# A change to a kernel

A Trainium2 kernel in raw Bass. Each change is traced through the code before it is run; then its result is given, and at the end why.

## The inputs

From the reference program:

~~~python
kernel_name = 'mk_xattn_ffn_d2_seqx_r4_06b957'
~~~

The reference program's inputs, by name, type and shape:

~~~text
x: float32 [4, 512, 512]
fside_BxS2xS2_0: float32 [4, 512, 512]
ctx_1024: float32 [4, 512, 256]
L0_ffn_lut: float32 [16]
L0_ffn_gate_idx: int32 [1376, 512]
L0_ffn_up_idx: int32 [1376, 512]
L0_ffn_down_idx: int32 [512, 1376]
L1_xattn_in_proj_w: float32 [512, 256]
L1_xattn_conv_w: float32 [512, 1, 4]
L1_xattn_conv_b: float32 [512]
L1_xattn_x_proj_w: float32 [48, 512]
L1_xattn_dt_proj_w: float32 [512, 16]
L1_xattn_dt_proj_b: float32 [512]
L1_xattn_A_log: float32 [512, 16]
L1_xattn_D: float32 [512]
L1_ffn_gate_w: float32 [512, 32]
L1_ffn_w_gate: float32 [32, 512, 192]
L1_ffn_w_up: float32 [32, 512, 192]
L1_ffn_w_down: float32 [32, 192, 512]
~~~

## The kernel

This version passes the check below. Parts that the changes do not touch are left out, as marked.

~~~python
import math
from contextlib import ExitStack
import concourse.bass as bass
from concourse import mybir
P = 128
F32 = mybir.dt.float32
F32R = mybir.dt.float32r
BF16 = mybir.dt.bfloat16
I32 = mybir.dt.int32
U32 = mybir.dt.uint32
ALU = mybir.AluOpType
ACT = mybir.ActivationFunctionType
AX_X = mybir.AxisListType.X
NB, S, D = 4, 512, 512
DC = D // P
TT = S // P
DM = 256
MC = DM // P
NST = 16
RANK = 16
XD = RANK + 2 * NST
INTER = 1376
CH = -(-INTER // P)
# ... lines 24 to 26 left out
PITCH = 560
NOBODY = 65536
class Link:
    def __init__(self, eng, sem, base=0):
        self.eng, self.sem, self.base, self.n = eng, sem, base, 0
    def __call__(self, ins):
        ins.then_inc(self.sem, 1)
        self.n += 1
        self.eng.wait_ge(self.sem, self.base + self.n)
START = 4
def need(eng, sem, n, more=0):
# ... lines 38 to 53 left out
def fill(eng, s, zero, i, n, filled):
    eng.dma_start(s["XG"][0:XROWS, :].rearrange("(p r) n -> p r n", p=P)[:, bass.ds(i, n), :],
                  zero[:, :].unsqueeze(1).to_broadcast([P, n, PITCH])).then_inc(filled, 16)
# ... lines 57 to 59 left out
GU = 256
PAIRS = 8
ROWS_H = P // 2
WHALVES = 2 * CH
SLOTS = PAIRS * WHALVES
# ... lines 65 to 70 stand in the diff
AFTER = ({"x_cols": 4, "w_cols": 4, "x_rows": 4, "w_rows": 4, "w_max": 0, "x_back": 3, "w_scale": 0, "w_back": 3,
# ... lines 72 to 110 left out
        return self.readers[self.first[n, stage] + pairs_of(n, stage) - 1][1]
# ... lines 112 to 123 stand in the diff
        eps = sb("eps_col", [P, 1], F32)
        power = sb("power", [P, TT], F32)
        half = sb("half", [P, DC], F32)
        zero = sb("zero", [P, TT], F32)
# ... lines 128 to 136 stand in the diff
        lutlo = sb("lutlo", [P, PAIRS], F32R)
# ... lines 138 to 170 stand in the diff
        nmr = sb("nmr", [P, TT], F32)
# ... lines 172 to 175 left out
        sc = sb("sc", [P, 2, DC], F32)
# ... lines 177 to 182 stand in the diff
        lut_in = sem("lut_in")
# ... lines 184 to 186 left out
        x_in = [sem(f"x_in{q}") for q in range(2)]
        w_in = sem("w_in")
        c_in = sem("c_in")
        pool_made = sem("pool_made")
        pool_link = sem("pool_link")
# ... lines 192 to 210 left out
        bc_out = sem("bc_out")
        u_out = sem("u_out")
        dt_out = sem("dt_out")
# ... lines 214 to 223 left out
        dg_ready = sem("dg_ready")
# ... lines 225 to 231 stand in the diff
            return Q[:, 2 * (use % 2):2 * (use % 2) + 2, :]
        def chunks(n):
            return DC if n % 2 == 0 else GU // P
# ... lines 235 to 238 left out
        def _(sp):
# ... lines 240 to 246 left out
            def store_w(h):
                i, k = divmod(h, 2)
                sp.wait_ge(evicted, 3 * h + 3)
                for q in range(2):
                    sp.dma_start(s["W"][i][k * ROWS_H:(k + 1) * ROWS_H, q * WCH:(q + 1) * WCH],
                                 wst[q * ROWS_H:(q + 1) * ROWS_H, h % 2, :, :].rearrange("p a n -> p (a n)").bitcast(F32)
                                 ).then_inc(w_out[h % 2], 16)
# ... lines 254 to 260 stand in the diff
                sp.dma_start(wt[:, :, :], d["fw"][b].rearrange("(t p) n -> p t n", p=P)).then_inc(w_in, 16)
            def load_c(b):
                if b > 0:
                    sp.wait_ge(pair_full, uses(2 * b - 1, "w_cols")[-1] + 1)
                sp.dma_start(ct[:, :, :], d["ctx"][b].rearrange("(t p) n -> p t n", p=P)).then_inc(c_in, 16)
            def load_ctx(b):
                if b > 0:
                    sp.wait_ge(in_ready, DC * b)
# ... lines 269 to 275 stand in the diff
            def store_dt(b):
                sp.wait_ge(du_ready, 2 * b + 2)
                sp.dma_start(s["DT"][b], v[:, :, :]).then_inc(dt_out, 16)
                sp.dma_start(s["DU"][b], w1[:, :, :]).then_inc(dt_out, 16)
            sp.dma_start(lut[:, :, :].rearrange("p j k -> p (j k)"), d["lut"].rearrange("(a n) -> a n", a=1).to_broadcast([P, 16])).then_inc(lut_in, 16)
            load_idx(0)
            load_x(0)
            load_w(0)
            load_idx(1)
# ... lines 285 to 293 stand in the diff
                    store_w(t // PAIRS - 1)
# ... lines 295 to 300 left out
                if o == 9 and b > 0 and b + 1 < NB:
                    load_x(b + 1)
                if po == 18 and pb + 1 < NB:
                    load_ctx(pb + 1)
                if po == 22 and pb < NB:
# ... lines 306 to 315 stand in the diff
            nc.gpsimd.memset(zeros[:, 0:D], 0.0).then_inc(pool_made, 1)
            nc.gpsimd.memset(zeros[:, D:D + 1].bitcast(I32), NOBODY).then_inc(pool_made, 1)
            nc.gpsimd.memset(zeros[:, D + 1:PITCH], 0.0).then_inc(pool_made, 1)
            nc.gpsimd.memset(ident[:, :], 0.0).then_inc(pool_made, 1)
            nc.gpsimd.memset(ident2[:, :], 0.0).then_inc(pool_made, 1)
            nc.gpsimd.iota(kcoli[:, :], pattern=[[2, PAIRS]], base=0, channel_multiplier=0).then_inc(pool_made, 1)
            pool.wait_ge(pool_made, 6)
            nc.gpsimd.affine_select(out=ident[:, :], in_=ident[:, :], compare_op=ALU.not_equal, fill=1.0, base=0,
                                    pattern=[[-1, P]], channel_multiplier=1).then_inc(pool_made, 1)
            nc.gpsimd.affine_select(out=ident2[:, :], in_=ident2[:, :], compare_op=ALU.not_equal, fill=1.0, base=0,
                                    pattern=[[-1, ROWS_H]], channel_multiplier=1).then_inc(pool_made, 1)
            pool.wait_ge(pool_made, 8)
            nc.gpsimd.affine_select(out=ident2[:, :], in_=ident2[:, :], compare_op=ALU.not_equal, fill=1.0, base=-ROWS_H,
                                    pattern=[[-1, ROWS_H]], channel_multiplier=1).then_inc(pool_made, 1)
            for m, x in ((ones, 1.0), (eps, EPS), (power, -0.5), (half, 0.5), (zero, 0.0), (magic, MAGIC), (away, -MAGIC),
                         (one, 1.0)):
                nc.gpsimd.memset(m[:, :], x).then_inc(pool_made, 1)
# ... lines 333 to 479 left out
        def _(act):
            act.dma_start(inT[:, :, :], d["inT"].rearrange("(k p) n -> p k n", p=P)).then_inc(small_in, 16)
# ... lines 482 to 486 left out
            act.wait_ge(pool_made, 17)
# ... lines 488 to 494 stand in the diff
                if h > 1:
                    act.wait_ge(w_out[h % 2], 32 * (h // 2))
                for n in range(3):
                    nc.scalar.activation(wst[:, h % 2, n, :], L[:, n, :], ACT.Copy).then_inc(evicted, 1)
# ... lines 499 to 507 left out
            def silu_of_conv(b, m):
                k = DC * b + m
                act.wait_ge(conv_ready, k + 1)
                if b > 0:
                    act.wait_ge(u_out, 16 * b)
# ... lines 513 to 576 left out
            def quantise(n, stage, q, r):
                W = chunks(n) * P
                per = 2 * D // W
                for i, use in enumerate(uses(n, stage)):
                    act.wait_ge(inv_ready, inv_count(n, q) - pairs_of(n, stage) + i + 1)
                    rows = pair(use).rearrange("p a n -> p (a n)")
                    for k in range(per):
                        t = per * i + k
                        last = nc.scalar.activation(r[:, t, 0:W], rows[:, k * W:(k + 1) * W], ACT.Identity,
                                                    bias=magic[:, :], scale=inv[:, q, t:t + 1])
                    last.then_inc(by["act"], 1)
            def whole(n, stage, xT):
                for i, use in enumerate(uses(n, stage)):
                    act.wait_ge(pair_full, use + 1)
                    nc.scalar.activation(xT[:, 2 * i:2 * i + 2, :], pair(use), ACT.Identity,
                                         bias=away[:, :]).then_inc(by["act"], 1)
            normalise(0)
            for n in range(LINEARS):
# ... lines 595 to 610 left out
                nc.scalar.activation(wscB[:, :], pair(use)[:, 0, :], ACT.Copy).then_inc(by["act"], 1)
                whole(n, "w_back", wqT)
                aside(after["w_back"])
                if lin == 0:
                    act.wait_ge(by["dve"], uses.read(n, "product"))
                    nc.scalar.activation(sg[:, :, :], h[:, :, 0:GU], ACT.Silu).then_inc(silu_ready, 1)
# ... lines 617 to 619 left out
            act.wait_ge(bc_out, 16 * NB)
        @block.vector
        def _(dve):
            link = Link(dve, dve_link)
            dve.wait_ge(pool_made, 17)
# ... lines 625 to 631 stand in the diff
                last.then_inc(var_ready, 1)
            def one_hot(t):
                h, j = divmod(t, PAIRS)
# ... lines 635 to 721 left out
            for n in range(LINEARS):
# ... lines 723 to 745 left out
                for i, use in enumerate(uses(n, "product")):
                    dve.wait_ge(pair_full, use + 1)
                    for t in range(2):
                        last = nc.vector.scalar_tensor_tensor(out=h[:, 2 * i + t, :], in0=pair(use)[:, t, :],
                                                              scalar=xsc[:, 0, 2 * i + t:2 * i + t + 1], in1=wscB[:, :],
                                                              op0=ALU.mult, op1=ALU.mult)
                    last.then_inc(by["dve"], 1)
                dve.wait_ge(by["dve"], uses.read(n, "product"))
                if lin == 0:
                    aside(2)
                    dve.wait_ge(silu_ready, b + 1)
# ... lines 757 to 763 stand in the diff
UNITS = GROUPS * DC
HALF = S // 2
HT = TT // 2
HALVES = 2 * CH
# ... lines 768 to 773 left out
STBUF = 3
HBUF = 4
HN = NG // 2
E_N = 32
# ... lines 778 to 781 left out
CAP = 2 * (NB * S * TOP // E_N)
STRIDE = CAP + 4
# ... lines 784 to 787 left out
EW = DC * GUC
RW = EW + 2 * D
# ... lines 790 to 803 left out
FIRST_BYTE = 16512
LAST_BYTE = 229344
class Place:
    def __init__(self, nc, prefix, first, end):
        self.nc, self.prefix, self.at, self.end = nc, prefix, first, end
    def __call__(self, name, shape, dt):
        size = math.prod(shape[1:]) * (2 if dt == BF16 else 4)
        h = self.nc.alloc_sbuf_tensor_at(self.prefix + name, shape, dt, offset=self.at)
        self.at += -(-size // 32) * 32
        assert self.at <= self.end, (name, self.at, self.end)
        return h
# ... lines 815 to 820 left out
def downs_of_slot(g):
    l = g % UNITS
    if l == Z_SLOT - 1:
# ... lines 824 to 830 stand in the diff
        sems, over_sems = [], []
        def sem(name):
            sems.append(ctx.enter_context(nc.semaphore("late_" + name)))
            return sems[-1]
        def over_sem(name):
            over_sems.append(ctx.enter_context(nc.semaphore("over_" + name)))
            return over_sems[-1]
        ident_at = FIRST_BYTE
        state_at = ident_at + 2048
        weight_at = state_at + 94208
# ... lines 841 to 846 stand in the diff
# ... lines 847 to 850 left out
        stats = few("stats", [P, 3, TT, 6], F32)
        mv = few("mv", [P, 3, TT, 2], F32)
        rstd = few("rstd", [P, 3, TT], F32)
        nmr = few("nmr", [P, 3, TT], F32)
        sb = Place(nc, "mix_", state_at, weight_at)
        Bb = sb("Bb", [P, GROUPS, NG, S], F32)
        Cb = sb("Cb", [P, GROUPS, NG, S], F32)
        th = sb("th", [P, 2, HALF], F32)
        hf = sb("hf", [P, 2, HALF], F32)
        st = sb("st", [P, STBUF, NG, S], F32)
        sb = Place(nc, "moe_", state_at, weight_at)
        XB = sb("XB", [P, TILES, PITCH], F32)
# ... lines 863 to 865 left out
        sb = Place(nc, "moe_", state_at + TILES * PITCH * 4, weight_at)
        rT = sb("rT", [P, 2, DC, S], F32)
        sb = Place(nc, "mix_", weight_at, half_at)
# ... lines 869 to 872 left out
        sb = Place(nc, "moe_", weight_at, half_at)
        whi = sb("whi", [P, 2, RW], F32R)
        wlo = sb("wlo", [P, 2, RW], F32R)
        sb = Place(nc, "mix_", half_at, row_at)
        hhi = sb("hhi", [P, HBUF, HALF], F32R)
        hlo = sb("hlo", [P, HBUF, HALF], F32R)
        dt = sb("dt", [P, 2, S], F32)
        du = sb("du", [P, 2, S], F32)
        u = sb("u", [P, 2, S], F32)
        sb = Place(nc, "moe_", half_at, row_at)
        rows_in = sb("xt", [P, RING, D], F32)
        ha = sb("ha", [P, 2, HALF_U], F32)
        hc = sb("hc", [P, 2, HALF_U], F32)
        sb = Place(nc, "mix_", row_at, LAST_BYTE)
        xn = sb("xn", [P, TT, D], F32)
        y = sb("y", [P, 2, TT, D], F32)
        xt = sb("xt", [P, 2, TT, D], F32)
        x2 = sb("x2", [P, TT, D], F32)
        sb = Place(nc, "moe_", row_at, small_at)
        ahi = sb("ahi", [P, 2, UNIT], F32R)
        alo = sb("alo", [P, 2, UNIT], F32R)
        chl = sb("chl", [P, 2, UNIT], F32R)
        sb = Place(nc, "moe_", small_at, small_at + 16384)
        onesb = sb("onesb", [P, P], BF16)
        tri = sb("tri", [P, P], BF16)
        last_rowi = sb("last_rowi", [P, E_N], I32)
        last_row = sb("last_row", [P, E_N], F32)
        gw = sb("gw", [P, DC, E_N], F32)
# ... lines 901 to 913 left out
        sb = Place(nc, "moe_", small_at + 16384, LAST_BYTE)
        ys = sb("ys", [P, YBUF, D], F32)
        sb = Place(nc, "moe_", state_at, state_at + TILES * PITCH * 4)
# ... lines 917 to 928 left out
        const_in = sem("const_in")
        pool_made = sem("pool_made")
        a_made = sem("a_made")
        x_in = [sem(f"x_in{i}") for i in range(2)]
        dt_du_in = [sem(f"dt_du_in{i}") for i in range(2)]
        u_in = [sem(f"u_in{i}") for i in range(2)]
        b_in = [sem(f"b_in{i}") for i in range(GROUPS)]
# ... lines 936 to 941 left out
        pool_link = sem("pool_link")
# ... lines 943 to 953 left out
        dbu_ready = sem("dbu_ready")
        scanned = sem("scanned")
        prod_ready = sem("prod_ready")
        unit_done = sem("unit_done")
# ... lines 958 to 964 left out
# ... lines 965 to 972 stand in the diff
# ... lines 973 to 1022 left out
        block = ctx.enter_context(nc.Block())
        part = [slice(0, EW // 2), slice(EW // 2, EW), slice(EW, RW)]
# ... lines 1025 to 1030 stand in the diff
            return len(range(q, n, YBUF)) - stored(q, n)
        def row_of(n):
            e, j = divmod(n, NT)
            return e * STRIDE + P * j, TILE_ROWS[j]
        def more_than_unit(eng):
            _, loaded = nc.values_load_multi_w_load_instructions(flag[0:1, bass.ds(0, 1), 0:1], engines=[eng.engine])
            return loaded[0].with_bounds(min_val=0, max_val=NB * S)
        def all_out(eng, n):
            for q in range(YBUF):
                if n <= LATE_TILES:
                    eng.wait_ge(y_stored[q], 16 * stored(q, n))
                elif added(q, n):
                    eng.wait_ge(y_added[q], 16 * added(q, n))
# ... lines 1044 to 1049 left out
        def _(sp):
            def load_column(b, c):
                k = DC * b + c
                n = k // 2
                if n > 0:
                    sp.wait_ge(da_ready, GROUPS * NG * (k - 1))
                sp.dma_start(dt[:, k % 2, :], s["DT"][b][:, c, :]).then_inc(dt_du_in[k % 2], 16)
                if n > 0:
                    sp.wait_ge(dbu_ready, GROUPS * (k - 1))
                sp.dma_start(du[:, k % 2, :], s["DU"][b][:, c, :]).then_inc(dt_du_in[k % 2], 16)
            def load_u(b, c):
                k = DC * b + c
                if k > 1:
                    sp.wait_ge(unit_done, GROUPS * (k - 1))
                sp.dma_start(u[:, k % 2, :], s["U"][b][:, c, :]).then_inc(u_in[k % 2], 16)
            def load_b(b, q):
                if b > 0:
                    sp.wait_ge(dbu_ready, UNITS * (b - 1) + GROUPS * (DC - 1) + q + 1)
                sp.dma_start(Bb[:, q, :, :], s["BC"][b][NG * q:NG * q + NG, :].unsqueeze(0).to_broadcast([P, NG, S])
                             ).then_inc(b_in[q], 16)
            def load_c(b, q):
                if b > 0:
                    sp.wait_ge(prod_ready, 2 * (UNITS * (b - 1) + GROUPS * (DC - 1) + q + 1))
                sp.dma_start(Cb[:, q, :, :],
                             s["BC"][b][NST + NG * q:NST + NG * q + NG, :].unsqueeze(0).to_broadcast([P, NG, S])
                             ).then_inc(c_in[q], 16)
# ... lines 1076 to 1081 stand in the diff
                    for q in range(2):
                        sp.wait_ge(w_out[q], 32 * (j + 1))
                if j >= UPBUF:
                    sp.wait_ge(gu_ready, 2 * (j - UPBUF) + 2)
                sp.dma_start(wup[:, j % UPBUF, :, :].bitcast(F32),
                             s["W"][j % CH].rearrange("p (v n) -> p v n", v=2)[:, :, 0:UPW]).then_inc(up_in[j % UPBUF], 16)
            def load_down(j):
                if j < CH:
                    for q in range(2):
                        sp.wait_ge(w_out[q], 32 * (j + 1))
                if j >= DNBUF:
                    sp.wait_ge(half_done, 2 * (j - DNBUF) + 2)
                sp.dma_start(wdn[:, j % DNBUF, :, :].bitcast(F32),
                             s["W"][j % CH].rearrange("p (v n) -> p v n", v=2)[:, :, UPW:WCH]).then_inc(dn_in[j % DNBUF], 16)
# ... lines 1096 to 1098 left out
            def store_xn(b):
                sp.wait_ge(norm_ready[2], TT * b + TT)
# ... lines 1101 to 1116 stand in the diff
            load_down(1)
            load_column(0, 1)
# ... lines 1119 to 1193 left out
            for b in range(NB - 1):
                sp.wait_ge(dbu_ready, ALL - NB + b + 2)
                sp.wait_ge(xn_out, 16 * b + 16)
# ... lines 1197 to 1203 stand in the diff
            sp.wait_ge(half_done, NB * HALVES)
# ... lines 1205 to 1236 left out
            sp.wait_ge(filled, 16 * (FILLS + 2))
            all_out(sp, NT * E_N)
            sp.wait_ge(late_added, 16 * LATE_TILES)
# ... lines 1240 to 1245 stand in the diff
            nc.gpsimd.memset(ident[:, :], 0.0).then_inc(pool_made, 1)
# ... lines 1247 to 1266 stand in the diff
                link(nc.gpsimd.tensor_tensor(rstd[:, w, :], rstd[:, w, :], power[:, :], ALU.pow))
                link(nc.gpsimd.tensor_tensor(nmr[:, w, :], mv[:, w, :, 0], rstd[:, w, :], ALU.mult))
                nc.gpsimd.tensor_tensor(nmr[:, w, :], zero[:, :], nmr[:, w, :], ALU.subtract).then_inc(rstd_ready[w], 1)
            def last_scale(w, p):
# ... lines 1271 to 1274 left out
                nc.gpsimd.tensor_tensor(nmr[:, w, own], nmr[:, w, own], rstd[:, w, own], ALU.mult).then_inc(rstd_ready[w], 1)
            def z_by_tanh(b, t):
                pool.wait_ge(tz_ready, TT * b + t + 1)
                tz = xt[:, b % 2, t, :]
# ... lines 1279 to 1290 stand in the diff
                                        oob_is_err=False).then_inc(sent[k], 16)
# ... lines 1292 to 1300 left out
            def add_result(e, j):
# ... lines 1302 to 1304 left out
                pool.indirect_dma_start(out=out_rows,
                                        out_offset=bass.IndirectOffsetOnAxis(ap=meta[0:rows, e % MBUF, j, 0:1].bitcast(U32), axis=0),
                                        in_=ys[0:rows, n % YBUF, :], in_offset=None, bounds_check=NB * S - 1,
                                        oob_is_err=False, compute_op=ALU.add).then_inc(y_added[n % YBUF], 16)
            def add_late(i):
# ... lines 1310 to 1314 left out
                pool.indirect_dma_start(out=s["LS"],
# ... lines 1316 to 1322 stand in the diff
                    scale_and_shift(0, b)
                if l == 3 and b > 0:
                    scale_and_shift(1, b - 1)
                if g < ALL - 1:
                    inputs_product(g + 1)
# ... lines 1328 to 1334 left out
            pool.wait_ge(prod_ready, 2 * ALL)
            nc.gpsimd.iota(XB[:, :, D:D + 1].bitcast(I32), pattern=[[P, TILES], [1, 1]], base=0,
                           channel_multiplier=1).then_inc(ids_made, 1)
            nc.gpsimd.memset(XB[:, :, D + META:PITCH], 0.0).then_inc(ids_made, 1)
# ... lines 1339 to 1381 left out
        def _(pe):
# ... lines 1383 to 1469 left out
            def choice_transposes(b, t):
# ... lines 1471 to 1482 left out
                    last = nc.tensor.transpose(stage[:, c * P:(c + 1) * P], XB[:, n, c * P:(c + 1) * P], ident[:, :])
# ... lines 1484 to 1490 stand in the diff
                if b > 1 and t == 0:
                    pe.wait_ge(yz_ready, NB)
                pe.wait_ge(rT_copied, TT * b + t + 1)
                for c in range(DC):
                    last = nc.tensor.matmul(choice_bank(b, 0, t, t + 1), rT[:, b % 2, c, t * P:(t + 1) * P], gw[:, c, :],
# ... lines 1496 to 1498 left out
            def transposes_and_logits(b):
                for t in range(TT + 1):
                    if t < TT:
                        choice_transposes(b, t)
                    if t > 0:
# ... lines 1504 to 1510 stand in the diff
                                     mask[:, i, :].unsqueeze(1).to_broadcast([P, TT, E_N]), start=(i == 0), stop=False)
                pe.wait_ge(mask_ready, b + 1)
                for t in range(TT - 1):
                    nc.tensor.matmul(choice_bank(b, 1, t + 1, TT), onesb[:, :],
                                     mask[:, b * TT + t, :].unsqueeze(1).to_broadcast([P, TT - 1 - t, E_N]),
# ... lines 1516 to 1589 left out
            def tile_down(e, j):
# ... lines 1591 to 1604 left out
                w1, w2 = slice(EW, EW + D), slice(EW + D, RW)
# ... lines 1606 to 1638 left out
            with pe.If(n > UNIT):
                pe.wait_ge(ys_ready, NT * E_N)
                with pe.Fori(0, E_N) as e:
                    for j in range(OVER_T):
# ... lines 1643 to 1658 left out
                        w1, w2 = slice(EW, EW + D), slice(EW + D, RW)
                        steps = [(ahi[:, 0, tok], whi[:, 0, w1]), (alo[:, 0, tok], whi[:, 0, w1]),
                                 (ahi[:, 0, tok], wlo[:, 0, w1]), (chl[:, 0, tok], whi[:, 0, w2]),
# ... lines 1662 to 1664 left out
                        last.then_inc(o_y, 1)
# ... lines 1666 to 1672 stand in the diff
            act.wait_ge(a_made, 2)
            def decay(step):
                g, n = divmod(step, NG)
                if g >= ALL:
# ... lines 1677 to 1683 stand in the diff
                nc.scalar.activation(dA, dt[:, k % 2, :], ACT.Exp, scale=A[:, c, m:m + 1]).then_inc(da_ready, 1)
# ... lines 1685 to 1697 left out
                                     scale=dskip[:, k % DC:k % DC + 1]).then_inc(ud_ready, 1)
# ... lines 1699 to 1704 stand in the diff
# ... lines 1705 to 1717 left out
            def tanh_z(b, t):
                act.wait_ge(norm_ready[1], TT * b + t + 1)
                act.wait_ge(x2_ready, b + 1)
                nc.scalar.activation(xt[:, b % 2, t, :], xn[:, t, :], ACT.Tanh, scale=0.5).then_inc(tz_ready, 1)
# ... lines 1722 to 1925 left out
            with act.If(n > UNIT):
                all_out(act, NT * E_N)
                with act.Fori(0, E_N) as e:
# ... lines 1929 to 1931 left out
                    for j in range(OVER_T):
# ... lines 1933 to 1945 left out
                        nc.scalar.activation(ys[0:OVER_R, 0, :], YY[0:OVER_R, 0, :], ACT.Copy,
# ... lines 1947 to 1953 stand in the diff
                    last = nc.vector.bn_stats(stats[:, w, t, :], x[:, t, :])
                link(last)
            def aggregate(w):
                for t in range(TT):
                    last = nc.vector.bn_aggr(mv[:, w, t, :], stats[:, w, t, :])
                last.then_inc(var_ready[w], 1)
            def hidden(i):
# ... lines 1961 to 1963 left out
                nc.vector.scalar_tensor_tensor(out=hf[:, i % 2, :], in0=th[:, i % 2, :], scalar=0.5,
                                               in1=G[:, i % 2, 1, :], op0=ALU.mult, op1=ALU.mult).then_inc(h_ready, 1)
# ... lines 1966 to 1971 left out
            def scan(step):
                g, n = divmod(step, NG)
                if n == 0:
                    dve.wait_ge(dbu_ready, g + 1)
                dve.wait_ge(da_ready, step + 1)
                r = st[:, g % STBUF, n, :]
                nc.vector.tensor_tensor_scan(r, dA, r, 0.0, ALU.mult, ALU.add).then_inc(scanned, 1)
            def products(g, part):
                b, l = divmod(g, UNITS)
                own = slice(part * HN, (part + 1) * HN)
                r = st[:, g % STBUF, own, :]
                dve.wait_ge(c_in[l % GROUPS], 16 * b + 16)
                dve.wait_ge(scanned, NG * g + HN * (part + 1))
                nc.vector.tensor_tensor(r, r, Cb[:, l % GROUPS, own, :], ALU.mult).then_inc(prod_ready, 1)
# ... lines 1986 to 1991 stand in the diff
# ... lines 1992 to 2003 left out
            def last_moments(w, tiles):
# ... lines 2005 to 2008 left out
                nc.vector.tensor_scalar(nmr[:, w, own], mv[:, w, own, 0], -1.0, None, ALU.mult).then_inc(var_ready[w], 1)
# ... lines 2010 to 2105 left out
            def times_up(e, h, which):
# ... lines 2107 to 2112 left out
                nc.vector.tensor_tensor(t[own, h, :], t[own, h, :], Dp[up, m % 4, 0:HALF_U], ALU.mult).then_inc(e_h_ready, 1)
# ... lines 2114 to 2121 left out
            for g in range(ALL):
                b, l = divmod(g, UNITS)
                formed = halves_of_slot(g - 1)
                scan(NG * g)
# ... lines 2126 to 2132 stand in the diff
                    residual(b - 1, 1)
# ... lines 2134 to 2136 left out
                scan(NG * g + 1)
# ... lines 2138 to 2177 left out
# ... lines 2178 to 2184 stand in the diff
# ... lines 2185 to 2243 left out
            with dve.If(n > UNIT):
                with dve.Fori(0, E_N) as e:
                    need(dve, o_whi, e, 1)
                    nc.vector.tensor_tensor(wlo[:, 0, :], raw[:, 0, :], whi[:, 0, :].bitcast(F32), ALU.subtract).then_inc(o_wlo, 1)
                    for j in range(OVER_T):
# ... lines 2249 to 2254 left out
                        nc.vector.tensor_tensor(hc[0:F2, 0, 0:OVER_R], hc[0:F2, 0, 0:OVER_R], Dp[F2:P, 2, 0:OVER_R],
                                                ALU.mult).then_inc(o_h, 1)
# ... lines 2257 to 2261 left out
def build(nc, d, out, stage=None):
    s = {
        "W": nc.dram_tensor("w_halves", [CH, P, 2 * WCH], F32).ap(),
        "BC": nc.dram_tensor("bc_rows", [NB, 2 * NST, S], F32).ap(),
        "U": nc.dram_tensor("u_store", [NB, P, DC, S], F32).ap(),
        "DT": nc.dram_tensor("dt_store", [NB, P, DC, S], F32).ap(),
        "DU": nc.dram_tensor("du_store", [NB, P, DC, S], F32).ap(),
        "X1": nc.dram_tensor("x1_store", [NB, S, D], F32).ap(),
        "XN": nc.dram_tensor("xn_store", [NB, S, D], F32).ap(),
        "XG": nc.dram_tensor("x_by_expert", [XROWS + P, PITCH], F32).ap(),
        "LS": nc.dram_tensor("late_sum", [NB * S, D], F32).ap(),
    }
# ... lines 2274 to 2281 stand in the diff
    idx = np.zeros((CH, P, WCH), np.int32)
    for j in range(CH):
# ... lines 2284 to 2322 left out
~~~

## The check

Each version is built for the chip and then run in the instruction-level simulator with its race detector on. The run must end, and the outputs must be finite and agree with the reference within bounds. A version can fail by a data race, a semaphore race, a deadlock, NaN or inf, wrong values, a read of memory that it has not written, or a refusal by the build. The simulator fills memory that was never written with NaN and refuses most reads of bytes that still belong to an earlier tile.

## Change 1, to the kernel above

~~~diff
--- before.py
+++ after.py
@@ -65,6 +65,13 @@
 OH = 6
 AHEAD = 4
 FILLS_AT = range(4, 4 + 9 * 18, 9)
+AHEAD_AT = 170
+AHEAD_LOADS = 7
+STATE_AT = 18560
+HALF_AT = 157824
+DT_AT = 166016
+Y_AT = 186496
+XT_AT = 202880
 STAGES = ("x_cols", "w_cols", "x_rows", "w_rows", "w_max", "x_back", "w_scale", "w_back", "product")
 READER = {"x_cols": "act", "w_cols": "act", "x_rows": "act", "w_rows": "act", "w_max": "dve", "x_back": "act",
           "w_scale": "act", "w_back": "act", "product": "dve"}
@@ -112,12 +119,11 @@
 def batch_at(t, at):
     b, o = divmod(t - at, TURN)
     return b if o == 0 and 0 <= b < NB else -1
-def front_block(nc, d, s, filled, w_out):
+def front_block(nc, d, s, filled, w_out, x1_out, ahead_in):
     with ExitStack() as ctx:
-        def sb(name, shape, dt):
-            return ctx.enter_context(nc.sbuf_tensor("front_" + name, shape, dt))
         def sem(name):
             return ctx.enter_context(nc.semaphore("front_" + name))
+        sb = Place(nc, "front_", FIRST_BYTE, STATE_AT)
         ident = sb("ident", [P, P], F32)
         ident2 = sb("ident2", [P, ROWS_H], F32)
         ones = sb("ones", [P, P], F32)
@@ -128,9 +134,15 @@
         magic = sb("magic_col", [P, 1], F32)
         away = sb("minus_magic_col", [P, 1], F32)
         one = sb("one_col", [P, 1], F32)
-        zeros = sb("zeros", [P, PITCH], F32)
         kcoli = sb("kcoli", [P, PAIRS], I32)
         kcol = sb("kcol", [P, PAIRS], F32)
+        sb = Place(nc, "front_", STATE_AT, STATE_AT + 32768)
+        v = sb("v_all", [P, DC, S], F32)
+        e = sb("e_all", [P, DC, S], F32)
+        w1 = sb("w1_all", [P, DC, S], F32)
+        u = sb("u_all", [P, DC, S], F32)
+        sb = Place(nc, "front_", STATE_AT + 32768, HALF_AT)
+        zeros = sb("zeros", [P, PITCH], F32)
         lut = sb("lut", [P, PAIRS, 2], F32)
         lutc = sb("lutc", [P, PAIRS], F32)
         luthi = sb("luthi", [P, PAIRS], F32R)
@@ -138,33 +150,19 @@
         pick = sb("pick", [P, PAIRS, 2, ROWS_H], F32R)
         idx = sb("idx", [P, 2, WCH], I32)
         oh = sb("oh", [P, OH, WCH], F32R)
-        wst = sb("wst", [P, 2, 3, S], F32R)
-        ctxT = sb("ctxT", [P, MC, S], F32)
-        inT = sb("inT", [P, MC, D], F32)
         convw = sb("convw", [P, DC, 4], F32)
         cv = sb("cv", [P, 2, S], F32)
         xpT = sb("xpT", [P, DC, XD], F32)
         dpT = sb("dpT", [RANK, D], F32)
         convb = sb("convb", [P, DC], F32)
         dtb = sb("dtb", [P, DC], F32)
-        u = sb("u_all", [P, DC, S], F32)
         xd = sb("xd", [XD, S], F32)
-        v = sb("v_all", [P, DC, S], F32)
-        e = sb("e_all", [P, DC, S], F32)
-        w1 = sb("w1_all", [P, DC, S], F32)
-        xt = sb("xt", [P, 2, TT, D], F32)
+        xt0 = sb("xt0", [P, TT, D], F32)
         wt = sb("wt", [P, TT, D], F32)
         ct = sb("ct", [P, TT, GU], F32)
         xn = sb("xn", [P, TT, D], F32)
-        sg = sb("sg", [P, TT, GU], F32)
-        xsT = sb("xsT", [P, DC, S], F32)
-        wsT = sb("wsT", [P, DC, S], F32)
-        rw = sb("rw", [P, TT, D], F32)
         xqT = sb("xqT", [P, DC, S], BF16)
         wqT = sb("wqT", [P, DC, S], BF16)
-        dg = sb("dg", [P, DC, P], F32)
-        wscB = sb("wscB", [P, S], F32)
-        rx, h = xn, wsT
         stats = sb("stats", [P, TT, 6], F32)
         mv = sb("mv", [P, TT, 2], F32)
         rstd = sb("rstd", [P, TT], F32)
@@ -177,6 +175,28 @@
         xm = sb("xm", [P, 2, TT], F32)
         xsc = sb("xsc", [P, 2, TT], F32)
         inv = sb("inv", [P, 2, TT], F32)
+        sb = Place(nc, "front_", HALF_AT, DT_AT)
+        xsT = sb("xsT", [P, DC, S], F32)
+        sb = Place(nc, "front_", DT_AT, DT_AT + 8192)
+        ctxT = sb("ctxT", [P, MC, S], F32)
+        inT = sb("inT", [P, MC, D], F32)
+        sb = Place(nc, "front_", DT_AT + 8192, Y_AT)
+        sg = sb("sg", [P, TT, GU], F32)
+        rw = sb("rw", [P, TT, D], F32)
+        sb = Place(nc, "front_", Y_AT, XT_AT)
+        wst = sb("wst", [P, 2, 3, S], F32R)
+        dg = sb("dg", [P, DC, P], F32)
+        wscB = sb("wscB", [P, S], F32)
+        sb = Place(nc, "front_", XT_AT + 8192, LAST_BYTE)
+        wsT = sb("wsT", [P, DC, S], F32)
+        xt1 = sb("xt1", [P, TT, D], F32)
+        xt = (xt0, xt1)
+        rx, h = xn, wsT
+        ahead = Place(nc, "ahead_", STATE_AT, STATE_AT + 32768)("Bb", [P, GROUPS, NG, S], F32)
+        sb = Place(nc, "ahead_", DT_AT, DT_AT + 8192)
+        ahead_dt = sb("dt", [P, 2, S], F32)
+        ahead_du = sb("du", [P, 2, S], F32)
+        ahead_x = Place(nc, "ahead_", XT_AT, XT_AT + 8192)("xt", [P, TT, D], F32)
         L = ctx.enter_context(nc.psum_tensor("front_L", [P, 3, S], F32))
         J = ctx.enter_context(nc.psum_tensor("front_J", [P, S], F32))
         Q = ctx.enter_context(nc.psum_tensor("front_Q", [P, 4, S], F32))
@@ -225,7 +245,6 @@
         silu_ready = sem("silu_ready")
         a_ready = sem("a_ready")
         x1_ready = sem("x1_ready")
-        x1_out = sem("x1_out")
         uses = PairUses()
         block = ctx.enter_context(nc.Block())
         def pair(use):
@@ -254,7 +273,7 @@
             def load_x(b):
                 if b > 1:
                     sp.wait_ge(x1_out, 16 * (b - 1))
-                sp.dma_start(xt[:, b % 2, :, :], d["x"][b].rearrange("(t p) n -> p t n", p=P)).then_inc(x_in[b % 2], 16)
+                sp.dma_start(xt[b % 2][:, :, :], d["x"][b].rearrange("(t p) n -> p t n", p=P)).then_inc(x_in[b % 2], 16)
             def load_w(b):
                 if b > 0:
                     sp.wait_ge(pair_full, uses(2 * b - 2, "w_cols")[-1] + 1)
@@ -269,7 +288,7 @@
                 sp.dma_start(ctxT[:, :, :], d["ctxT"][b].rearrange("(k p) n -> p k n", p=P)).then_inc(ctx_in, 16)
             def store_x1(b):
                 sp.wait_ge(x1_ready, b + 1)
-                sp.dma_start(s["X1"][b].rearrange("(t p) n -> p t n", p=P), xt[:, b % 2, :, :]).then_inc(x1_out, 16)
+                sp.dma_start(s["X1"][b].rearrange("(t p) n -> p t n", p=P), xt[b % 2][:, :, :]).then_inc(x1_out, 16)
             def store_u(b):
                 sp.wait_ge(u_ready, DC * b + DC)
                 sp.dma_start(s["U"][b], u[:, :, :]).then_inc(u_out, 16)
@@ -285,9 +304,21 @@
             load_ctx(0)
             load_c(0)
             load_x(1)
+            def load_ahead():
+                sp.wait_ge(bc_out, 16 * NB)
+                sp.wait_ge(u_out, 16 * NB)
+                sp.wait_ge(dt_out, 32 * NB)
+                sp.dma_start(ahead_dt[:, 0, :], s["DT"][0][:, 0, :]).then_inc(ahead_in, 16)
+                sp.dma_start(ahead_du[:, 0, :], s["DU"][0][:, 0, :]).then_inc(ahead_in, 16)
+                for q in range(GROUPS):
+                    sp.dma_start(ahead[:, q, :, :], s["BC"][0][NG * q:NG * q + NG, :].unsqueeze(0).to_broadcast([P, NG, S])
+                                 ).then_inc(ahead_in, 16)
+                sp.dma_start(ahead_x[:, :, :], s["X1"][0].rearrange("(t p) n -> p t n", p=P)).then_inc(ahead_in, 16)
             for t in range(SLOTS + 8):
                 b, o = divmod(t, PER_BATCH)
                 pb, po = divmod(t, TURN)
+                if t == AHEAD_AT:
+                    load_ahead()
                 if t % PAIRS == 1 and 1 < t // PAIRS + 1 < WHALVES:
                     load_idx(t // PAIRS + 1)
                 if t % PAIRS == 2 and 0 < t // PAIRS <= WHALVES:
@@ -306,10 +337,6 @@
                     store_u(pb)
                 if po == 0 and 0 < pb <= NB:
                     store_dt(pb - 1)
-            sp.wait_ge(bc_out, 16 * NB)
-            sp.wait_ge(u_out, 16 * NB)
-            sp.wait_ge(dt_out, 32 * NB)
-            sp.wait_ge(x1_out, 16 * NB)
             sp.wait_ge(filled, 16 * (FILLS + 2))
         @block.gpsimd
         def _(pool):
@@ -488,7 +515,7 @@
             def normalise(b):
                 act.wait_ge(rstd_ready, b + 1)
                 for t in range(TT):
-                    nc.scalar.activation(xn[:, t, :], xt[:, b % 2, t, :], ACT.Identity, bias=nmr[:, t:t + 1],
+                    nc.scalar.activation(xn[:, t, :], xt[b % 2][:, t, :], ACT.Identity, bias=nmr[:, t:t + 1],
                                          scale=rstd[:, t:t + 1]).then_inc(xn_ready, 1)
             def evict(h):
                 act.wait_ge(slot_done, PAIRS * h + PAIRS)
@@ -625,7 +652,7 @@
             def moments(b):
                 dve.wait_ge(x_in[b % 2], 16 * (b // 2) + 16)
                 for t in range(TT):
-                    last = nc.vector.bn_stats(stats[:, t, :], xt[:, b % 2, t, :])
+                    last = nc.vector.bn_stats(stats[:, t, :], xt[b % 2][:, t, :])
                 link(last)
                 for t in range(TT):
                     last = nc.vector.bn_aggr(mv[:, t, :], stats[:, t, :])
@@ -757,7 +784,7 @@
                     nc.vector.tensor_tensor(sg[:, :, :], sg[:, :, :], h[:, :, GU:2 * GU], ALU.mult).then_inc(a_ready, 1)
                     aside(after["product"] - 2)
                 else:
-                    nc.vector.tensor_tensor(xt[:, b % 2, :, :], xt[:, b % 2, :, :], h[:, :, :], ALU.add).then_inc(x1_ready, 1)
+                    nc.vector.tensor_tensor(xt[b % 2][:, :, :], xt[b % 2][:, :, :], h[:, :, :], ALU.add).then_inc(x1_ready, 1)
                     aside(after["product"])
 NG = 4
 GROUPS = NST // NG
@@ -824,7 +851,7 @@
         return []
     early = halves_of_slot(g - 3) if l == Z_SLOT else []
     return early + halves_of_slot(g - 2)
-def mix_and_experts_block(nc, d, s, out, filled, w_out):
+def mix_and_experts_block(nc, d, s, out, filled, w_out, x1_out, ahead_in):
     ALL = NB * UNITS
     assert sum(len(halves_of_slot(g)) for g in range(ALL)) == NB * HALVES
     with ExitStack() as ctx:
@@ -841,6 +868,7 @@
         half_at = weight_at + 45056
         row_at = half_at + 20480
         small_at = row_at + 16384
+        assert (state_at, half_at, half_at + 8192, row_at + 8192, row_at + 24576) == (STATE_AT, HALF_AT, DT_AT, Y_AT, XT_AT)
         few = Place(nc, "mix_", ident_at, state_at)
         ident = few("ident", [P, P], F32)
         eps = few("eps_col", [P, 1], F32)
@@ -965,8 +993,6 @@
         x3_ready = sem("x3_ready")
         x3_out = sem("x3_out")
         xn_out = sem("xn_out")
-        g_in = sem("g_in")
-        made = sem("made")
         ids_made = sem("ids_made")
         xb_in = [sem(f"xb_in{b}") for b in range(NB - 1)]
         rT_ready = sem("rT_ready")
@@ -1025,6 +1051,11 @@
         out_rows = out.rearrange("b s n -> (b s) n")
         LATE_TILES = NT * DEFER
         MERGE = DEFER + 1 + -(-LATE_TILES // LATE_PER)
+        def wait_column(eng, k):
+            if k == 0:
+                eng.wait_ge(ahead_in, 16 * AHEAD_LOADS)
+            else:
+                eng.wait_ge(dt_du_in[k % 2], 32 * (k // 2) + 32 * (k % 2))
         def stored(q, n):
             return len(range(q, min(n, LATE_TILES), YBUF))
         def added(q, n):
@@ -1076,6 +1107,7 @@
             def load_x(b):
                 if b > 1:
                     sp.wait_ge(x3_ready, b - 1)
+                sp.wait_ge(x1_out, 16 * b + 16)
                 sp.dma_start(xt[:, b % 2, :, :], s["X1"][b].rearrange("(t p) n -> p t n", p=P)).then_inc(x_in[b % 2], 16)
             def load_up(j):
                 if j < CH:
@@ -1101,16 +1133,11 @@
                 sp.dma_start(s["XN"][b].rearrange("(t p) n -> p t n", p=P), x2[:, :, :]).then_inc(xn_out, 16)
             sp.dma_start(A[:, :, :], d["alog"]).then_inc(const_in, 16)
             sp.dma_start(dskip[:, :], d["dskip"]).then_inc(const_in, 16)
-            load_column(0, 0)
-            load_b(0, 0)
             load_c(0, 0)
-            load_x(0)
-            load_b(0, 1)
             load_c(0, 1)
             load_up(0)
             load_down(0)
             for q in (2, 3):
-                load_b(0, q)
                 load_c(0, q)
             load_u(0, 0)
             load_up(1)
@@ -1197,7 +1224,7 @@
                 sp.dma_start(XB[:, b * TT:(b + 1) * TT, 0:D], s["XN"][b].rearrange("(t p) n -> p t n", p=P)
                              ).then_inc(xb_in[b], 16)
             sp.wait_ge(x3_ready, NB - 1)
-            sp.dma_start(gw[:, :, :], d["gw"].rearrange("(c p) e -> p c e", p=P)).then_inc(g_in, 16)
+            sp.dma_start(gw[:, :, :], d["gw"].rearrange("(c p) e -> p c e", p=P)).then_inc(const_in, 16)
             load_raw(0)
             load_raw(1)
             store_x3(NB - 1)
@@ -1240,6 +1267,22 @@
             sp.wait_ge(merged, 16)
         @block.gpsimd
         def _(pool):
+            link = Link(pool, pool_link)
+            def inputs_product(g):
+                b, l = divmod(g, UNITS)
+                c, q = divmod(l, GROUPS)
+                k = DC * b + c
+                wait_column(pool, k)
+                if b > 0:
+                    pool.wait_ge(b_in[q], 16 * b)
+                if g >= STBUF:
+                    pool.wait_ge(unit_done, g - STBUF + 1)
+                if g >= 2:
+                    pool.wait_ge(prod_ready, 2 * (g - 1))
+                nc.gpsimd.tensor_tensor(st[:, g % STBUF, :, :], Bb[:, q, :, :],
+                                        du[:, k % 2, :].unsqueeze(1).to_broadcast([P, NG, S]),
+                                        ALU.mult).then_inc(dbu_ready, 1)
+            inputs_product(0)
             nc.gpsimd.memset(eps[:, :], EPS).then_inc(pool_made, 1)
             nc.gpsimd.memset(power[:, :], -0.5).then_inc(pool_made, 1)
             nc.gpsimd.memset(zero[:, :], 0.0).then_inc(pool_made, 1)
@@ -1247,20 +1290,6 @@
             pool.wait_ge(pool_made, 4)
             nc.gpsimd.affine_select(out=ident[:, :], in_=ident[:, :], compare_op=ALU.not_equal, fill=1.0, base=0,
                                     pattern=[[-1, P]], channel_multiplier=1).then_inc(pool_made, 1)
-            link = Link(pool, pool_link)
-            def inputs_product(g):
-                b, l = divmod(g, UNITS)
-                c, q = divmod(l, GROUPS)
-                k = DC * b + c
-                pool.wait_ge(dt_du_in[k % 2], 32 * (k // 2) + 32)
-                pool.wait_ge(b_in[q], 16 * b + 16)
-                if g >= STBUF:
-                    pool.wait_ge(unit_done, g - STBUF + 1)
-                if g >= 2:
-                    pool.wait_ge(prod_ready, 2 * (g - 1))
-                nc.gpsimd.tensor_tensor(st[:, g % STBUF, :, :], Bb[:, q, :, :],
-                                        du[:, k % 2, :].unsqueeze(1).to_broadcast([P, NG, S]),
-                                        ALU.mult).then_inc(dbu_ready, 1)
             def scale_and_shift(w, n):
                 pool.wait_ge(var_ready[w], n + 1)
                 link(nc.gpsimd.tensor_tensor(rstd[:, w, :], mv[:, w, :, 1], eps[:, :].to_broadcast([P, TT]), ALU.add))
@@ -1279,12 +1308,12 @@
                 nc.gpsimd.tensor_tensor(tz, tz, xn[:, t, :], ALU.mult).then_inc(zz_ready, 1)
             def constants():
                 pool.wait_ge(x3_ready, NB - 1)
-                nc.gpsimd.memset(onesb[:, :], 1.0).then_inc(made, 1)
-                nc.gpsimd.memset(tri[:, :], 1.0).then_inc(made, 1)
-                nc.gpsimd.iota(last_rowi[:, :], pattern=[[STRIDE, E_N]], base=0, channel_multiplier=0).then_inc(made, 1)
-                pool.wait_ge(made, 3)
+                nc.gpsimd.memset(onesb[:, :], 1.0).then_inc(pool_made, 6)
+                nc.gpsimd.memset(tri[:, :], 1.0).then_inc(pool_made, 6)
+                nc.gpsimd.iota(last_rowi[:, :], pattern=[[STRIDE, E_N]], base=0, channel_multiplier=0).then_inc(pool_made, 6)
+                pool.wait_ge(pool_made, 8)
                 nc.gpsimd.affine_select(out=tri[:, :], in_=tri[:, :], compare_op=ALU.is_gt, fill=0.0, base=0,
-                                        pattern=[[1, P]], channel_multiplier=-1).then_inc(made, 1)
+                                        pattern=[[1, P]], channel_multiplier=-1).then_inc(pool_made, 6)
             def send(i, k):
                 pool.indirect_dma_start(out=s["XG"], out_offset=bass.IndirectOffsetOnAxis(ap=where[:, i, k:k + 1], axis=0),
                                         in_=XB[:, i, :], in_offset=None, bounds_check=XROWS - 1,
@@ -1316,7 +1345,6 @@
                                         out_offset=bass.IndirectOffsetOnAxis(ap=late_id[0:rows, q, 0:1].bitcast(U32), axis=0),
                                         in_=yl[0:rows, q, :], in_offset=None, bounds_check=NB * S - 1,
                                         oob_is_err=False, compute_op=ALU.add).then_inc(late_added, 16)
-            inputs_product(0)
             for g in range(ALL):
                 b, l = divmod(g, UNITS)
                 if l == 1:
@@ -1484,7 +1512,7 @@
                 last.then_inc(rT_ready, 1)
             def logits(b, t):
                 if b + t == 0:
-                    pe.wait_ge(g_in, 16)
+                    pe.wait_ge(const_in, 48)
                     pe.wait_ge(scanned, NG * ALL)
                 if b == 1 and t == 0:
                     pe.wait_ge(y_copied, NB * DC)
@@ -1504,7 +1532,7 @@
                         logits(b, t - 1)
             def ranks(b):
                 if b == 0:
-                    pe.wait_ge(made, 4)
+                    pe.wait_ge(pool_made, 9)
                 pe.wait_ge(shifted, b + 1)
                 for i in range(b * TT):
                     nc.tensor.matmul(choice_bank(b, 1, 0, TT), onesb[:, :],
@@ -1666,7 +1694,6 @@
         @block.scalar
         def _(act):
             act.wait_ge(const_in, 32)
-            act.wait_ge(pool_made, 5)
             nc.scalar.activation(A[:, :, :], A[:, :, :], ACT.Exp).then_inc(a_made, 1)
             act.wait_ge(a_made, 1)
             nc.scalar.mul(A[:, :, :], A[:, :, :], -1.0).then_inc(a_made, 1)
@@ -1677,7 +1704,7 @@
                     return
                 k, q = divmod(g, GROUPS)
                 if q == 0 and n == 0:
-                    act.wait_ge(dt_du_in[k % 2], 32 * (k // 2) + 32)
+                    wait_column(act, k)
                 if step > 0:
                     act.wait_ge(scanned, step)
                 c, m = k % DC, NG * q + n
@@ -1699,6 +1726,9 @@
             def copy_y(k):
                 b, c = divmod(k, DC)
                 act.wait_ge(unit_done, GROUPS * k + GROUPS)
+                if b == 0:
+                    for q in range(2):
+                        act.wait_ge(w_out[q], 32 * CH)
                 if b > 1:
                     act.wait_ge(x3_ready, b - 1)
                 nc.scalar.activation(y[:, (b + 1) % 2, :, c * P:(c + 1) * P], Y, ACT.Copy).then_inc(y_copied, 1)
@@ -1947,7 +1977,6 @@
                                              scale=over_meta[0:OVER_R, 2:3]).then_inc(o_ys, 1)
         @block.vector
         def _(dve):
-            dve.wait_ge(pool_made, 5)
             link = Link(dve, dve_link)
             def moments(w, x, ts):
                 for t in ts:
@@ -1986,6 +2015,8 @@
             def residual(b, t):
                 if t == 0:
                     dve.wait_ge(half_done, HALVES * b + HALVES)
+                    if b == 0:
+                        dve.wait_ge(x1_out, 16 * NB)
                     if b > 0:
                         dve.wait_ge(xn_out, 16 * b)
                 last = nc.vector.tensor_tensor(x2[:, t, :], xt[:, b % 2, t, :], Dp[:, t, :], ALU.add)
@@ -2126,7 +2157,10 @@
                 for i in formed[:1]:
                     hidden(i)
                 if l == 0:
-                    dve.wait_ge(x_in[b % 2], 16 * (b // 2) + 16)
+                    if b == 0:
+                        dve.wait_ge(ahead_in, 16 * AHEAD_LOADS)
+                    else:
+                        dve.wait_ge(x_in[b % 2], 16 * (b // 2) + 16 * (b % 2))
                     moments(0, xt[:, b % 2, :, :], (0, 1))
                 if l == 2 and b > 0:
                     residual(b - 1, 0)
@@ -2178,7 +2212,7 @@
             for i in halves_of_slot(ALL - 1):
                 hidden(i)
                 low_half(i)
-            dve.wait_ge(made, 4)
+            dve.wait_ge(pool_made, 9)
             link(nc.vector.tensor_copy(last_row[:, :], last_rowi[:, :]))
             link(nc.vector.tensor_scalar(last_row[:, :], last_row[:, :], -1.0, AWAY, ALU.mult, ALU.add))
             last_residual(0)
@@ -2274,8 +2308,10 @@
     with ExitStack() as whole:
         filled = whole.enter_context(nc.semaphore("rows_filled"))
         w_out = [whole.enter_context(nc.semaphore(f"w_out{q}")) for q in range(2)]
-        front_block(nc, d, s, filled, w_out)
-        mix_and_experts_block(nc, d, s, out, filled, w_out)
+        x1_out = whole.enter_context(nc.semaphore("x1_out"))
+        ahead_in = whole.enter_context(nc.semaphore("ahead_in"))
+        front_block(nc, d, s, filled, w_out, x1_out, ahead_in)
+        mix_and_experts_block(nc, d, s, out, filled, w_out, x1_out, ahead_in)
 def lay_out(inputs):
     import numpy as np
     g = {k: np.asarray(v) for k, v in inputs.items()}
~~~

### Trace

1. The hunks in order.
 - New address constants, AHEAD_AT = 170, AHEAD_LOADS = 7.
 - `front_block` gains `x1_out`, `ahead_in`; its SBUF moves to `Place` at fixed offsets; `xt` becomes `xt0`/`xt1`; `ahead_*` tensors alias later `mix_*` ones.
 - `load_ahead()` at t = 170; the four closing SP waits go.
 - `xt[b % 2]` renames in SP, ACT and DVE code.
 - `mix_and_experts_block`: an assert; `g_in` and `made` dropped; `wait_column`; `load_x` waits `x1_out`; first loads of dt, du, Bb and xt dropped; gw counts on `const_in`.
 - Pool: `inputs_product(0)` moved first; `constants()` counts on `pool_made`.
 - PE and DVE waits become `pool_made` 9 and `const_in` 48; ACT and DVE lose `wait_ge(pool_made, 5)`; `copy_y`, `residual` and slot 0 gain waits; semaphores move to `build`.

2. Addresses. state_at = 16512 + 2048 = 18560; half_at = 18560 + 94208 + 45056 = 157824; half_at + 8192 = 166016; row_at = 178304, so row_at + 8192 = 186496 and row_at + 24576 = 202880. All five constants agree with the assert. First region: 512 + 256 + 512 + 7·32 + 2·32 = 1568 of 2048 bytes. v, e, w1, u fill 4·8192 = 32768 exactly. ctxT + inT = 8192. wst 12288 + dg 2048 + wscB 2048 = 16384 exactly. wsT + xt1 end at 227456, below 229344. The space closes.

3. Aliases. Bb is 4·4·512·4 = 32768 at 18560, matching `ahead`. dt and du follow hhi and hlo (8192), so they start at 166016 and 170112, matching `ahead_dt`, `ahead_du`. Mix xt follows xn (8192) and y (16384), at 202880, matching `ahead_x`. The front places nothing in 202880..211072. The names match the bytes.

4. Can `load_ahead` overwrite live v, w1, u, or read X1[0] too early? It waits `bc_out` 64, `u_out` 64, `dt_out` 128, so those stores have landed. X1[0]: SP passed `x1_out` 16 in `load_x(2)` and 32 in `load_x(3)`, both before t = 170 if a batch takes about 44 slots. Readers of e are left out.

5. Could SP block itself at t = 170? `store_dt(3)` is issued at t = 4·TURN; TURN is in lines left out, so this needs TURN ≤ 42. Nothing printed fixes it. `store_w(20)` and `store_w(21)` come later, but `evict(21)` needs `w_out[1]` 320, met by h = 19 at t = 162, so the tail of evictions does not wait on SP. No cycle is shown.

6. Stores in flight over the block boundary. wst is overwritten by y: `copy_y` for b = 0 waits `w_out[q]` 352 = 32·11, closed. xt1 lies at 219264, under x2: `residual(0, 0)` waits `x1_out` 64, closed. xt0 lies near 116064, inside the weight region, under `xThi` and `xTlo`, which ACT and DVE write. The X1 store of batch 2 from xt0 is no longer awaited before those writes in any printed line. The Trainium skill (the DMA page) says two DMAs on one queue are not ordered by being there, while a semaphore write lands after earlier writes of its SDMA engine; later full-width stores, such as `store_dt(3)`, were awaited. Whether this is an ordered overlap depends on where `store_x1(2)` stands in left-out lines; it stays a doubt only.

7. Load counts. Ahead loads: dt, du, four Bb groups, x = 7, so 112. `wait_column`: k = 1 gives 32 on `dt_du_in[1]`; k = 2 gives 32 on `dt_du_in[0]`, its first column there; k = 3 gives 64. `b_in` for b = 1 is 16. `x_in`: b = 1 gives 16, b = 2 gives 16, b = 3 gives 32. All match the dropped first loads. `const_in`: alog, dskip, gw = 48, and gw is issued only after `x3_ready` NB − 1, so ACT's wait for 32 at the start cannot be met by it.

8. Pool start. `inputs_product(0)` reads Bb and du after `ahead_in` 112 and writes st. The constants follow: four memsets of +1, a wait for 4, then `affine_select` +1, so `pool_made` stands at 5. Pool's own use of eps, power and zero comes after that wait. Which ACT or DVE instruction reads these constants directly is not printed.

9. `constants()`. Is each wait still the count that its producers reach? `pool_made` enters at 5. `nc.gpsimd.memset(onesb[:, :], 1.0).then_inc(pool_made, 6)` makes 11. The memset of `tri` makes 17, the `iota` into `last_rowi` 23, the `affine_select` on `tri` 29. The waits are `pool.wait_ge(pool_made, 8)` and, on PE and DVE, `pool_made` 9. Those are 5 + 3 and 5 + 4: counts for steps of 1, not of 6. Both 8 and 9 are met at 11, when only `onesb` is complete. The old code waited `made` 3 and 4 with steps of 1.

10. What that leaves open on Pool. `affine_select` reads and writes `tri` directly after the `iota` and the `tri` memset. The wait for 8 covers only the `onesb` memset, so nothing waits for the memset of `tri`. The Trainium skill (the GPSIMD page) says that consecutive Pool instructions are no barrier between the cores and that completion gates only what waits on the semaphore. It also says each core keeps to its own 16 partitions, so on silicon same-partition order might save this pair. The unsynchronised pair still lacks a semaphore edge.

11. What the wait for 9 covers across engines. DVE: `dve.wait_ge(pool_made, 9)` then `tensor_copy(last_row, last_rowi)`. The wait is met by the `onesb` memset, and the `iota` writing `last_rowi` is two Pool instructions later. DVE and Pool are separate queues. PE: in `ranks(0)`, `pe.wait_ge(pool_made, 9)` likewise does not cover the `affine_select` that completes `tri`. This wait by itself does not order the accesses.

12. Is it rather a semaphore race? All `pool_made` increments come from Pool's one queue, in its order, and the wait for 9 is always met by the first +6. The meaning of the wait is fixed; it merely covers too little. The missing order is on the memory itself: `tri`.

13. Weighing. The removal of front waits (step 6) and TURN (step 5) are possible faults resting on unseen lines. The counts in `constants()` are certain on every schedule: the thresholds 8 and 9 admit readers after one of four writers. A race detector should report `tri` between the memset and the `affine_select`. The forecast is a data race.

Verdict before the run: it fails with a data race (chance of passing: 7 in 100).

### Result

The version read memory that it had not written, or went out of bounds.

~~~text
RuntimeError: Attempt to read data for sbuf tensor mix_Bb_3828 (id: 79) accessed memory that's potentially conflicting with
  - ahead_Bb_108 (line 838, 
~~~

## Trying a fix

The message, cut after "(line 838,", says that a read through `mix_Bb` met bytes that belong to `ahead_Bb`. `load_ahead()` writes all four groups at STATE_AT = 18560 through `ahead`; `load_b(0, q)` is gone, so `inputs_product(0)` reads those bytes through the second handle `Bb`. Step 3 matched the addresses, but the simulator also follows the handle. The `ahead` allocation sets it off. `ahead_dt`, `ahead_du` and `ahead_x` have the same slip. Each buffer needs one handle for both blocks: `build` can allocate the four and pass them, whereas loading again in the later block would undo the change. Step 9 found a separate slip: four increments of 6 on `pool_made` stand against waits for 8 and 9; increments of 1 give exactly 8 and 9.

~~~diff
--- before.py
+++ after.py
@@ -120,5 +120,5 @@
     b, o = divmod(t - at, TURN)
     return b if o == 0 and 0 <= b < NB else -1
-def front_block(nc, d, s, filled, w_out, x1_out, ahead_in):
+def front_block(nc, d, s, filled, w_out, x1_out, ahead_in, ahead_tiles):
     with ExitStack() as ctx:
         def sem(name):
@@ -193,9 +193,5 @@
         xt = (xt0, xt1)
         rx, h = xn, wsT
-        ahead = Place(nc, "ahead_", STATE_AT, STATE_AT + 32768)("Bb", [P, GROUPS, NG, S], F32)
-        sb = Place(nc, "ahead_", DT_AT, DT_AT + 8192)
-        ahead_dt = sb("dt", [P, 2, S], F32)
-        ahead_du = sb("du", [P, 2, S], F32)
-        ahead_x = Place(nc, "ahead_", XT_AT, XT_AT + 8192)("xt", [P, TT, D], F32)
+        ahead, ahead_dt, ahead_du, ahead_x = ahead_tiles
         L = ctx.enter_context(nc.psum_tensor("front_L", [P, 3, S], F32))
         J = ctx.enter_context(nc.psum_tensor("front_J", [P, S], F32))
@@ -314,5 +310,5 @@
                     sp.dma_start(ahead[:, q, :, :], s["BC"][0][NG * q:NG * q + NG, :].unsqueeze(0).to_broadcast([P, NG, S])
                                  ).then_inc(ahead_in, 16)
-                sp.dma_start(ahead_x[:, :, :], s["X1"][0].rearrange("(t p) n -> p t n", p=P)).then_inc(ahead_in, 16)
+                sp.dma_start(ahead_x[:, 0, :, :], s["X1"][0].rearrange("(t p) n -> p t n", p=P)).then_inc(ahead_in, 16)
             for t in range(SLOTS + 8):
                 b, o = divmod(t, PER_BATCH)
@@ -852,5 +848,5 @@
     early = halves_of_slot(g - 3) if l == Z_SLOT else []
     return early + halves_of_slot(g - 2)
-def mix_and_experts_block(nc, d, s, out, filled, w_out, x1_out, ahead_in):
+def mix_and_experts_block(nc, d, s, out, filled, w_out, x1_out, ahead_in, ahead_tiles):
     ALL = NB * UNITS
     assert sum(len(halves_of_slot(g)) for g in range(ALL)) == NB * HALVES
@@ -881,6 +877,6 @@
         rstd = few("rstd", [P, 3, TT], F32)
         nmr = few("nmr", [P, 3, TT], F32)
-        sb = Place(nc, "mix_", state_at, weight_at)
-        Bb = sb("Bb", [P, GROUPS, NG, S], F32)
+        Bb, dt, du, xt = ahead_tiles
+        sb = Place(nc, "mix_", state_at + 32768, weight_at)
         Cb = sb("Cb", [P, GROUPS, NG, S], F32)
         th = sb("th", [P, 2, HALF], F32)
@@ -905,6 +901,5 @@
         hhi = sb("hhi", [P, HBUF, HALF], F32R)
         hlo = sb("hlo", [P, HBUF, HALF], F32R)
-        dt = sb("dt", [P, 2, S], F32)
-        du = sb("du", [P, 2, S], F32)
+        sb = Place(nc, "mix_", half_at + 16384, row_at)
         u = sb("u", [P, 2, S], F32)
         sb = Place(nc, "moe_", half_at, row_at)
@@ -915,5 +910,5 @@
         xn = sb("xn", [P, TT, D], F32)
         y = sb("y", [P, 2, TT, D], F32)
-        xt = sb("xt", [P, 2, TT, D], F32)
+        sb = Place(nc, "mix_", row_at + 40960, LAST_BYTE)
         x2 = sb("x2", [P, TT, D], F32)
         sb = Place(nc, "moe_", row_at, small_at)
@@ -1309,10 +1304,10 @@
             def constants():
                 pool.wait_ge(x3_ready, NB - 1)
-                nc.gpsimd.memset(onesb[:, :], 1.0).then_inc(pool_made, 6)
-                nc.gpsimd.memset(tri[:, :], 1.0).then_inc(pool_made, 6)
-                nc.gpsimd.iota(last_rowi[:, :], pattern=[[STRIDE, E_N]], base=0, channel_multiplier=0).then_inc(pool_made, 6)
+                nc.gpsimd.memset(onesb[:, :], 1.0).then_inc(pool_made, 1)
+                nc.gpsimd.memset(tri[:, :], 1.0).then_inc(pool_made, 1)
+                nc.gpsimd.iota(last_rowi[:, :], pattern=[[STRIDE, E_N]], base=0, channel_multiplier=0).then_inc(pool_made, 1)
                 pool.wait_ge(pool_made, 8)
                 nc.gpsimd.affine_select(out=tri[:, :], in_=tri[:, :], compare_op=ALU.is_gt, fill=0.0, base=0,
-                                        pattern=[[1, P]], channel_multiplier=-1).then_inc(pool_made, 6)
+                                        pattern=[[1, P]], channel_multiplier=-1).then_inc(pool_made, 1)
             def send(i, k):
                 pool.indirect_dma_start(out=s["XG"], out_offset=bass.IndirectOffsetOnAxis(ap=where[:, i, k:k + 1], axis=0),
@@ -2311,6 +2306,10 @@
         x1_out = whole.enter_context(nc.semaphore("x1_out"))
         ahead_in = whole.enter_context(nc.semaphore("ahead_in"))
-        front_block(nc, d, s, filled, w_out, x1_out, ahead_in)
-        mix_and_experts_block(nc, d, s, out, filled, w_out, x1_out, ahead_in)
+        sb = Place(nc, "ahead_", DT_AT, DT_AT + 8192)
+        ahead_tiles = (Place(nc, "ahead_", STATE_AT, STATE_AT + 32768)("Bb", [P, GROUPS, NG, S], F32),
+                       sb("dt", [P, 2, S], F32), sb("du", [P, 2, S], F32),
+                       Place(nc, "ahead_", XT_AT, XT_AT + 16384)("xt", [P, 2, TT, D], F32))
+        front_block(nc, d, s, filled, w_out, x1_out, ahead_in, ahead_tiles)
+        mix_and_experts_block(nc, d, s, out, filled, w_out, x1_out, ahead_in, ahead_tiles)
 def lay_out(inputs):
     import numpy as np
~~~

Writer and readers now share one handle for each of the four buffers, and the remaining mix tensors keep their addresses: offsets 32768, 16384 and 40960 replace the tensors taken out. The second half of `xt` overlaps `wsT`, but only half 0 is loaded early. `pool_made` runs 5, 6, 7, 8, 9, which the waits match. The unawaited X1 store from `xt0` and the dropped waits for 5 remain doubts, so a hidden race could still show. Chance of passing: 72 in 100.

The patched version passed the check.

The run confirms that one handle per early-loaded buffer removes the refusal. For that fault the patch only quiets the check: addresses, transfers and waits stay the same, and it was not run on a chip. It gives up no early load. The steps of 1 on `pool_made` do add order that was missing, but no run tested that hunk alone. The doubts about the unawaited `xt0` store and the dropped waits for 5 led to no failure here; they rest on lines that are left out, and the printed lines do not settle them.

## Why change 1 failed

The rule comes from the check: most reads of bytes that still belong to an earlier tensor are refused, even where the two tensors start at the same address. Sharing addresses is not refused in itself: `mix_` and `moe_` tensors overlap in the version that passes. Before the change `load_b(0, q)` wrote Bb through the same handle that its reader uses, and the same held for `dt`, `du` and `xt`.

A chip would likely not be harmed by the split handles: the Trainium skill (the SBUF page) describes an operand as a start address with steps, and the code makes addresses and layouts equal over the loaded bytes and waits for all seven loads.

The trace in hindsight. The addresses in step 3 are right, but its last sentence, "The names match the bytes", claims more than it showed: only the addresses match. Comparing the writer `ahead[:, q, :, :]` with the reader `Bb[:, q, :, :]`, once the `load_b(0, ...)` calls were removed, would have shown two allocations. Step 8 followed `inputs_product(0)` to its read of Bb and again did not ask under which handle the bytes were written.

Steps 9 to 11 found a separate fault. The patched version does not have it: steps of 1 give 8 after the `iota` and 9 after the `affine_select`. The run of change 1 stopped on the other fault, so it does not show whether the detector would report that race. Step 13 ranked it first although Pool reads `Bb` before `constants()` runs.

To carry over. When a load is moved into an earlier block through a second tensor at the same address, check that the later reader uses the handle that was written. Equal offsets satisfy the address arithmetic, not this checker's ownership rule.
